# A change to a kernel

A Trainium2 kernel in Tile for eight cores. Each change is traced through the code before it is run; then its result is given, and at the end why.

## The inputs

From the reference program:

~~~python
kernel_name = 'mk_sandwich_d1_jaxref_r8_0d89ff'
~~~

The reference program's inputs, by name, type and shape, before any split over the cores:

~~~text
L0_attn_x: bfloat16 [16, 256, 128]
L0_attn_w_qkv: bfloat16 [128, 384]
L0_attn_w_out: bfloat16 [128, 128]
L0_attn_b_out: bfloat16 [128]
L0_ffn_ln1_w: bfloat16 [2, 128]
L0_ffn_ln1_b: bfloat16 [2, 128]
L0_ffn_ln2_w: bfloat16 [2, 128]
L0_ffn_ln2_b: bfloat16 [2, 128]
L0_ffn_wq: bfloat16 [2, 128, 128]
L0_ffn_wk: bfloat16 [2, 128, 128]
L0_ffn_wv: bfloat16 [2, 128, 128]
L0_ffn_wo: bfloat16 [2, 128, 128]
L0_ffn_bq: bfloat16 [2, 128]
L0_ffn_bk: bfloat16 [2, 128]
L0_ffn_bv: bfloat16 [2, 128]
L0_ffn_bo: bfloat16 [2, 128]
L0_ffn_gate_w: bfloat16 [2, 128, 8]
L0_ffn_gate_b: bfloat16 [2, 8]
L0_ffn_e_w1: bfloat16 [2, 8, 128, 512]
L0_ffn_e_b1: bfloat16 [2, 8, 512]
L0_ffn_e_w2: bfloat16 [2, 8, 512, 128]
L0_ffn_e_b2: bfloat16 [2, 8, 128]
~~~

## The kernel

This version passes the check below.

~~~python
import concourse.bass as bass
from concourse import mybir
ACT = mybir.ActivationFunctionType
ALU = mybir.AluOpType
AX = mybir.AxisListType
F32 = mybir.dt.float32
BF = mybir.dt.bfloat16
U32 = mybir.dt.uint32
ENG = mybir.EngineType
T = 256
D = 128
NE = 8
SCALE = 8.0 ** -0.5
SHIFT = 16.0
NEG = -30000.0
R_LO = 1e-36
R_HI = 1e30
RUN = {0: 256, 6: 480, 1: 512, 2: 704, 4: 864, 5: 960, 3: 1024}
NCOL = 1152
def input_shard_spec():
    return {"L0_attn_x": (("core_a", "core_b", "hbm"), None, None)}
def kernel(tc, ins, outs):
    nc = tc.nc
    out = outs[0]
    g = lambda n: ins["L0_ffn_" + n]
    with tc.sbuf_pool(name="const", bufs=1) as cp, \
         tc.sbuf_pool(name="work", bufs=2) as wp, \
         tc.sbuf_pool(name="res", bufs=1) as rp, \
         tc.psum_pool(name="psS", bufs=2) as psS, \
         tc.psum_pool(name="psP", bufs=1) as psP, \
         tc.psum_pool(name="psM", bufs=1) as psM:
        xb = []
        for s in range(2):
            t = cp.tile([128, 2, D], BF, name=f"xb{s}")
            (nc.sync, nc.scalar)[s].dma_start(out=t[:], in_=ins["L0_attn_x"][s].rearrange("(p b) d -> p b d", b=2))
            xb.append(t)
        def load(name, shape, src, dt=BF):
            t = cp.tile(shape, dt, name=name)
            nc.sync.dma_start(out=t[:], in_=src)
            return t
        wqkv = load("wqkv", [128, 384], ins["L0_attn_w_qkv"][:, :])
        brow = cp.tile([1, 3 * D + 16], BF, name="brow")
        nc.sync.dma_start(out=brow[:, 0:D], in_=ins["L0_attn_b_out"][:].unsqueeze(0))
        w_out = load("w_out", [128, D], ins["L0_attn_w_out"][:, :])
        rows = cp.tile([14, D], BF, name="rows")
        for i, n in enumerate(("ln1_w", "ln1_b", "ln2_w", "ln2_b", "bq", "bk", "bv")):
            nc.sync.dma_start(out=rows[2 * i:2 * i + 2, :], in_=g(n)[:, :])
        wl = {}
        for n in ("wq", "wk", "wv", "wo"):
            wl[n] = load(n, [128, 2, D], g(n)[:, :, :].rearrange("l d e -> d l e"))
        borow = load("borow", [1, 2 * D], g("bo")[:, :].rearrange("l d -> (l d)").unsqueeze(0))
        b1r = load("b1r", [16, 512], g("e_b1")[:, :, :].rearrange("l e f -> (l e) f"))
        gw = load("gw", [128, 2, NE], g("gate_w")[:, :, :].rearrange("l d e -> d l e"))
        nc.sync.dma_start(out=brow[:, 3 * D:], in_=g("gate_b")[:, :].rearrange("l d -> (l d)").unsqueeze(0))
        b2r = load("b2r", [1, 2, NE, D], g("e_b2")[:, :, :].unsqueeze(0))
        w1, w2 = [], []
        for l in range(2):
            a = cp.tile([128, NE, 512], BF, name=f"w1_{l}")
            b = cp.tile([128, NE, 4, D], BF, name=f"w2_{l}")
            for e0 in range(0, NE, 2):
                nc.sync.dma_start(out=a[:, e0:e0 + 2, :], in_=g("e_w1")[l, e0:e0 + 2].rearrange("e d f -> d e f"))
                nc.sync.dma_start(out=b[:, e0:e0 + 2], in_=g("e_w2")[l, e0:e0 + 2].rearrange("e (p c) d -> p e c d", c=4))
            w1.append(a)
            w2.append(b)
        ident = cp.tile([128, 128], BF, name="ident")
        nc.vector.memset(ident[:], 0.0)
        nc.gpsimd.affine_select(out=ident[:], in_=ident[:], pattern=[[-1, 128]], base=0,
                                channel_multiplier=1, compare_op=ALU.not_equal, fill=1.0)
        mhalf = cp.tile([128, 2], F32, name="mhalf")
        nc.vector.memset(mhalf[:], -0.5)
        cm1 = cp.tile([128, 32], BF, name="cm1")
        nc.vector.memset(cm1[:], 0.0)
        for q in range(4):
            v = cm1[32 * q:32 * q + 32]
            nc.gpsimd.affine_select(out=v, in_=v, pattern=[[1, 32]], base=0, channel_multiplier=-1,
                                    compare_op=ALU.is_ge, fill=NEG)
        ones = cp.tile([1, 128], BF, name="ones")
        nc.vector.memset(ones[:], 1.0)
        shiftc = cp.tile([128, 1], F32, name="shiftc")
        nc.vector.memset(shiftc[:], -SHIFT)
        def fold(name, n, view, axis):
            t = cp.tile([128, n], F32, name=name)
            nc.vector.tensor_reduce(t[:], view, axis=axis, op=ALU.add)
            return t
        jm = fold("jm", 4, ident[:].rearrange("p (g j f) -> p j g f", g=4, j=4), AX.XY)
        jmask = cp.tile([128, 8, 4, 32], BF, name="jmask")
        nc.vector.tensor_copy(jmask[:, 0], jm[:].unsqueeze(2).broadcast_to([128, 4, 32]))
        for n in (1, 2, 4):
            nc.vector.tensor_copy(jmask[:, n:2 * n], jmask[:, 0:n])
        rr = fold("rr", 32, ident[:].rearrange("p (q r) -> p r q", q=4), AX.X)
        ri = cp.tile([128, 4, 32], BF, name="ri")
        nc.vector.tensor_copy(ri[:], rr[:].unsqueeze(1).broadcast_to([128, 4, 32]))
        cm = cp.tile([128, 4, 32], BF, name="cm")
        nc.vector.tensor_copy(cm[:], cm1[:].unsqueeze(1).broadcast_to([128, 4, 32]))
        jr = fold("jr", 4, ident[:].rearrange("p (q r) -> p q r", q=4), AX.X)
        vblk = []
        for s in range(2):
            t = cp.tile([128, 32, 36], BF, name=f"vblk{s}")
            nc.vector.memset(t[:], 0.0)
            nc.vector.tensor_copy(t[:, :, 32:36], jr[:].unsqueeze(1).broadcast_to([128, 32, 4]))
            vblk.append(t[:].rearrange("p (i g) c -> p i g c", i=8))
        econ = cp.tile([128, 2], F32, name="econ")
        nc.vector.memset(econ[:], 2.718281828459045)
        onec = cp.tile([128, 1], BF, name="onec")
        nc.vector.memset(onec[:], 1.0)
        oner = cp.tile([1, 128], F32, name="oner")
        nc.vector.memset(oner[:], 1.0)
        iot = cp.tile([128, NE], F32, name="iot")
        nc.gpsimd.iota(iot[:], pattern=[[1, NE]], base=0, channel_multiplier=0, allow_small_or_imprecise_dtypes=True)
        rcall = cp.tile([128, 6, 32], F32, name="rcall")
        S_ = slice
        ppt = lambda shape, dt, name: psP.tile(shape, dt, name=name, tag="po", padded_shape=[128, 512] if len(shape) < 3 else [128, 2, 256])
        pmt = lambda shape, dt, name: psM.tile(shape, dt, name=name, tag="m")
        def moments(src, tag):
            st = wp.tile([128, 2, 6], F32, name="st", tag="st" + tag)
            mv = wp.tile([128, 2, 2], F32, name="mv", tag="mv" + tag)
            for b in range(2):
                nc.vector.bn_stats(st[:, b, :], src[:, b, :])
            for b in range(2):
                nc.vector.bn_aggr(mv[:, b, :], st[:, b, :])
            return mv
        def rsqrt(mv, tag, mul=1.0, add=1e-5):
            ve = wp.tile([128, 2], F32, name="ve", tag="ve" + tag)
            nc.vector.tensor_scalar(ve[:], mv[:, :, 1], mul, add, op0=ALU.mult, op1=ALU.add)
            rs = wp.tile([128, 2], F32, name="rs", tag="rs" + tag)
            nc.gpsimd.tensor_tensor(rs[:], ve[:], mhalf[:], op=ALU.pow)
            return rs
        def centered(src, mv, dt, tag):
            o = wp.tile([128, 2, D], dt, name="cen", tag="cen" + tag)
            for b in range(2):
                nc.vector.tensor_scalar(o[:, b, :], src[:, b, :], mv[:, b, 0:1], None, op0=ALU.subtract)
            return o
        def scaled(c, rs, tag):
            o = wp.tile([128, 2, D], BF, name="nrm", tag="nrm" + tag)
            for b in range(2):
                nc.vector.tensor_scalar(o[:, b, :], c[:, b, :], rs[:, b:b + 1], None, op0=ALU.mult)
            return o
        def transposed(xh, w, b, token_order, tag):
            p = pmt([128, 2, 128], BF, "pT")
            for k in range(2):
                nc.tensor.transpose(p[:, k, :], xh[:, k, :], ident[:])
            h = wp.tile([128, T], BF, name="hT", tag="hT" + tag)
            o = h[:].rearrange("d (p b) -> d b p", b=2) if token_order else h[:].rearrange("d (b p) -> d b p", b=2)
            if w is None:
                nc.vector.tensor_copy(o, p[:])
            else:
                nc.vector.tensor_scalar(o, p[:], w, b, op0=ALU.mult, op1=ALU.add)
            return h
        st8 = {}
        def keys_queries(s, hT, wq, wk, wv, bq, bk):
            pqk = pmt([128, 2, T], F32, "pqk")
            nc.tensor.matmul(pqk[:, 1, :], wk, hT[:], start=True, stop=True)
            nc.tensor.matmul(pqk[:, 0, :], wq, hT[:], start=True, stop=True)
            qT = wp.tile([128, T], BF, name="qT", tag=f"qT{s}")
            kT = wp.tile([128, T], BF, name="kT", tag=f"kT{s}")
            for o, p, c in ((kT, pqk[:, 1, :], bk), (qT, pqk[:, 0, :], bq)):
                if c is None:
                    nc.vector.tensor_copy(o[:], p)
                else:
                    nc.vector.tensor_scalar(o[:], p, c, None, op0=ALU.add)
            kb = wp.tile([128, 8, 4, 32], BF, name="kb", tag=f"kb{s}")
            kTb = kT[:].rearrange("d (i r) -> d i r", r=32).unsqueeze(2).broadcast_to([128, 8, 4, 32])
            for h in (S_(0, 4), S_(4, 8)):
                nc.vector.tensor_tensor(kb[:, h], kTb[:, h], jmask[:, h], op=ALU.mult)
            st8["qk", s] = qT, kb
            pv = pmt([128, 8, 32], F32, "pv")
            wvj = wv.rearrange("d (g j f) -> d j g f", j=4, f=8)
            for i in range(8):
                for j in range(4):
                    nc.tensor.matmul(pv[32 * j:32 * j + 32, i, :], hT[:, 32 * i:32 * i + 32], wvj[:, j],
                                     start=True, stop=True, skip_group_check=True)
            vc = wp.tile([128, 8, 4, 8], BF, name="vc", tag=f"vc{s}")
            nc.vector.tensor_copy(vc[:].rearrange("p i g f -> p (i g f)"), pv[:].rearrange("p i c -> p (i c)"))
            for j in range(4):
                r = S_(32 * j, 32 * j + 32)
                nc.gpsimd.tensor_copy(vblk[s][r, :, :, 8 * j:8 * j + 8], vc[r])
        def scores(s, q):
            qT, kb = st8["qk", s]
            r = S_(32 * q, 32 * q + 32)
            ps = psS.tile([128, 1536], F32, name="ps", tag="S")
            kbi = lambda i: kb[r, i].rearrange("p j r -> p (j r)")
            for h in (range(0, 4), range(4, 8)):
                nc.tensor.matmul(ps[:, 32 * h[0]:32 * h[0] + 128], ri[r].rearrange("p a b -> p (a b)"),
                                 cm[r].rearrange("p a b -> p (a b)"), start=True, stop=False, skip_group_check=True)
                for i in h:
                    nc.tensor.matmul(ps[:, 32 * i:32 * i + 32], kbi(i), qT[r, 32 * i:32 * i + 32],
                                     start=False, stop=True, skip_group_check=True)
                for i in h:
                    if i < 7:
                        n = T - 32 * (i + 1)
                        nc.tensor.matmul(ps[:, RUN[i]:RUN[i] + n], kbi(i), qT[r, 32 * (i + 1):T],
                                         start=True, stop=True, skip_group_check=True)
            return ps
        def probs(s, ps):
            pe = wp.tile([128, NCOL], BF, name="pe", tag="pe", bufs=4)
            nc.scalar.activation(pe[:], ps[:, 0:NCOL], ACT.Exp, bias=shiftc[:, 0:1], scale=SCALE)
            return pe
        def weighted(s, q, pe, po):
            for b in range(2):
                for i in range(4 * b + 4):
                    for c in range(4):
                        t = 4 * b + c
                        if t < i:
                            continue
                        k0 = 32 * i if t == i else RUN[i] + 32 * (t - i - 1)
                        nc.tensor.matmul(po[32 * c:32 * c + 32, b, q, :], pe[:, k0:k0 + 32], vblk[s][:, i, q, :],
                                         start=(i == 0), stop=(i == t), skip_group_check=True)
        def attend(s):
            ps = [scores(s, 0), scores(s, 1)]
            po = psP.tile([128, 2, 4, 36], F32, name="po", tag="po")
            for q in range(4):
                pe = probs(s, ps[q])
                if q < 2:
                    ps.append(scores(s, q + 2))
                weighted(s, q, pe, po)
            st8["po", s] = po
        def project(s, idx, wo, brow_ap):
            po = st8["po", s]
            rc = rcall[:, idx, :].rearrange("p (b g j) -> p b g j", b=2, g=4)
            nc.vector.reciprocal(rc, po[:, :, :, 32:36])
            o = wp.tile([128, 2, 4, 4, 8], BF, name="o", tag=f"o{s}")
            for b in range(2):
                nc.vector.tensor_tensor(o[:, b], po[:, b, :, 0:32].rearrange("p g (j f) -> p g j f", f=8),
                                        rc[:, b].unsqueeze(3).broadcast_to([128, 4, 4, 8]), op=ALU.mult)
            p = pmt([128, 2, 128], BF, "poT")
            for b in range(2):
                nc.tensor.transpose(p[:, b, :], o[:, b].rearrange("p g j f -> p (g j f)"), ident[:])
            oT = wp.tile([128, T], BF, name="oT", tag=f"oT{s}")
            nc.vector.tensor_copy(oT[:], p[:].rearrange("d b p -> d (b p)"))
            pj = pmt([128, 2, D], F32, "pj")
            for b in range(2):
                nc.tensor.matmul(pj[:, b, :], ones[:], brow_ap, start=True, stop=False)
                nc.tensor.matmul(pj[:, b, :], oT[:, b::2], wo, start=False, stop=True)
            return pj
        res = {}
        def first_pre(s):
            mv = moments(xb[s], f"x{s}")
            rs = rsqrt(mv, f"x{s}")
            xh = scaled(centered(xb[s], mv, BF, f"x{s}"), rs, f"x{s}")
            hT = transposed(xh, None, None, True, f"{s}")
            keys_queries(s, hT, wqkv[:, 0:128], wqkv[:, 128:256], wqkv[:, 256:384], None, None)
        def first_post(s):
            pj = project(s, s, w_out[:], brow[:, 0:D])
            mv = moments(pj, f"a{s}")
            rs = rsqrt(mv, f"a{s}")
            xs = rp.tile([128, 2, D], F32, name=f"xs_{s}")
            for b in range(2):
                nc.vector.scalar_tensor_tensor(xs[:, b, :], pj[:, b, :], rs[:, b:b + 1], xb[s][:, b, :],
                                               op0=ALU.mult, op1=ALU.add)
            mu = moments(xs, f"u{s}")
            rc = rsqrt(mu, f"v{s}", 1.0 + 1e-5, 1e-10)
            ru = rsqrt(mu, f"w{s}")
            xc = centered(xs, mu, F32, f"u{s}")
            xh = scaled(xc, rc, f"u{s}")
            u = rp.tile([128, 2, D], F32, name=f"u0_{s}")
            for b in range(2):
                nc.gpsimd.tensor_scalar(u[:, b, :], xc[:, b, :], ru[:, b:b + 1], None, op0=ALU.mult)
            off = wp.tile([128, 2], F32, name="off", tag=f"off{s}")
            nc.gpsimd.tensor_tensor(off[:], mv[:, :, 0], rs[:], op=ALU.mult)
            x1 = rp.tile([128, 2, D], F32, name=f"x1_{s}")
            for b in range(2):
                nc.gpsimd.tensor_scalar(x1[:, b, :], xs[:, b, :], off[:, b:b + 1], None, op0=ALU.subtract)
            res["x1", s], res["u", s], res["xh", s] = x1, u, xh
        def layer_pre(s, l):
            if l == 0:
                xh = res["xh", s]
            else:
                u = res["u", s]
                mv = moments(u, f"l{s}")
                rs = rsqrt(mv, f"l{s}")
                xh = scaled(centered(u, mv, BF, f"l{s}"), rs, f"l{s}")
            hT = transposed(xh, col("ln1_w", l), col("ln1_b", l), True, f"{s}")
            keys_queries(s, hT, wl["wq"][:, l, :], wl["wk"][:, l, :], wl["wv"][:, l, :], col("bq", l), col("bk", l))
        def layer_post(s, l):
            u = res["u", s]
            pj = project(s, 2 + 2 * l + s, wl["wo"][:, l, :], brow[:, D * (1 + l):D * (2 + l)])
            u2 = rp.tile([128, 2, D], F32, name=f"u{2 * l + 1}_{s}")
            nc.vector.tensor_tensor(u2[:], pj[:], u[:], op=ALU.add)
            res["u", s] = u2
        def pre_moe(s, l):
            u = res["u", s]
            mv = moments(u, f"l{s}")
            rs = rsqrt(mv, f"l{s}")
            xh = scaled(centered(u, mv, BF, f"l{s}"), rs, f"l{s}")
            hT = transposed(xh, col("ln2_w", l), col("ln2_b", l), False, f"m{s}")
            res["xh", s], res["hT", s] = xh, hT
        cols = cp.tile([128, 14], F32, name="cols")
        col = lambda n, l: cols[:, {"ln1_w": 0, "ln1_b": 2, "ln2_w": 4, "ln2_b": 6, "bq": 8, "bk": 10}[n] + l:][:, 0:1]
        b1t = cp.tile([128, 4, 2, NE], F32, name="b1t")
        gw32 = cp.tile([128, NE], F32, name="gw32")
        def prepare():
            pt = pmt([128, 64], BF, "pt")
            nc.tensor.transpose(pt[:, 0:14], rows[:], ident[0:14, 0:14])
            nc.vector.tensor_copy(cols[:], pt[:, 0:14])
            bvc = cp.tile([128, 2], BF, name="bvc")
            nc.vector.tensor_copy(bvc[:], pt[:, 12:14])
            pb = pmt([1, 2 * D], F32, "pb")
            for l in range(2):
                nc.tensor.matmul(pb[:, l * D:(l + 1) * D], bvc[:, l:l + 1], wl["wo"][:, l, :], start=True, stop=True)
            nc.vector.tensor_tensor(brow[0:1, D:3 * D], pb[:], borow[:], op=ALU.add)
            pt = pmt([128, 64], BF, "pt")
            for c in range(4):
                nc.tensor.transpose(pt[:, 16 * c:16 * c + 16], b1r[:, c::4], ident[0:16, 0:16])
            nc.vector.tensor_copy(b1t[:].rearrange("p c l e -> p (c l e)"), pt[:])
            nc.vector.tensor_copy(gw32[:], gw[:, 1, :])
        def token_gate(s):
            hT = res["hT", s]
            pg = pmt([128, 2, NE], F32, "pg")
            for b in range(2):
                nc.tensor.matmul(pg[:, b, :], hT[:, 128 * b:128 * b + 128], gw[:, 0, :], start=True, stop=False)
                nc.tensor.matmul(pg[:, b, :], ones[:], brow[:, 3 * D:3 * D + 8], start=False, stop=True)
            lg = wp.tile([128, 2, NE], F32, name="lg", tag="lg")
            nc.vector.tensor_copy(lg[:], pg[:])
            mx = wp.tile([128, 2, 8], F32, name="mx", tag="mx")
            ix = wp.tile([128, 2, 8], U32, name="ix", tag="ix")
            for b in range(2):
                nc.vector.max(mx[:, b, :], lg[:, b, :])
                nc.vector.max_index(ix[:, b, :], mx[:, b, :], lg[:, b, :])
            xf = wp.tile([128, 2, 2], F32, name="xf", tag="xf")
            nc.vector.tensor_copy(xf[:], ix[:, :, 0:2])
            ww = wp.tile([128, 2, 2], F32, name="ww", tag="ww")
            top2(ww[:, :, 0], ww[:, :, 1], mx[:, :, 0], mx[:, :, 1], 128, 2)
            cw = wp.tile([128, 2, NE], F32, name="cw", tag=f"cw{s}")
            t2 = wp.tile([128, 2, NE], F32, name="t2", tag="t2")
            for b in range(2):
                nc.vector.tensor_scalar(cw[:, b, :], iot[:], xf[:, b, 0:1], ww[:, b, 0:1],
                                        op0=ALU.is_equal, op1=ALU.mult)
                nc.vector.tensor_scalar(t2[:, b, :], iot[:], xf[:, b, 1:2], ww[:, b, 1:2],
                                        op0=ALU.is_equal, op1=ALU.mult)
            nc.vector.tensor_tensor(cw[:], cw[:], t2[:], op=ALU.add)
            res["cw", s] = cw
        def top2(wa, wb, va, vb_, p, n):
            d = wp.tile([p, n], F32, name="d", tag=f"d{p}")
            nc.vector.tensor_tensor(d[:], vb_, va, op=ALU.subtract)
            ex = wp.tile([p, n], F32, name="ex", tag=f"ex{p}")
            nc.gpsimd.tensor_tensor(ex[:], econ[0:p, 0:n], d[:], op=ALU.pow)
            dn = wp.tile([p, n], F32, name="dn", tag=f"dn{p}")
            nc.vector.tensor_scalar(dn[:], ex[:], 1.0, None, op0=ALU.add)
            nc.vector.reciprocal(wa, dn[:])
            nc.vector.tensor_tensor(wb, ex[:], wa, op=ALU.mult)
        def expert_up(s, w1e, bias):
            hT = res["hT", s]
            pu = psS.tile([128, 4, T], F32, name="pu", tag="S", padded_shape=[128, 6, T])
            gt = wp.tile([128, 4, T], BF, name="gt", tag="gt", bufs=3)
            for c in range(4):
                nc.tensor.matmul(pu[:, c, :], w1e(c), hT[:], start=True, stop=True)
                nc.scalar.activation(gt[:, c, :], pu[:, c, :], ACT.Gelu, bias=bias(c))
            return gt
        def expert_down(s, n, gt, w2e, b2e, weights):
            py = (pmt if n % 2 else ppt)([128, 2, D], F32, "py")
            for b in range(2):
                nc.tensor.matmul(py[:, b, :], ones[:], b2e, start=True, stop=False)
                for c in range(4):
                    nc.tensor.matmul(py[:, b, :], gt[:, c, 128 * b:128 * b + 128], w2e(c), start=False, stop=(c == 3))
            u = res["u", s]
            acc = wp.tile([128, 2, D], F32, name="acc", tag=f"acc{s}")
            for b in range(2):
                nc.vector.scalar_tensor_tensor(acc[:, b, :], py[:, b, :], weights(b), u[:, b, :],
                                               op0=ALU.mult, op1=ALU.add)
            res["u", s] = acc
        def pipelined(ups, downs):
            gts = [ups[0]()]
            for n, down in enumerate(downs):
                if n + 1 < len(ups):
                    gts.append(ups[n + 1]())
                down(n, gts[n])
        def token_up(s, e):
            return expert_up(s, lambda c: w1[0][:, e, c::4], lambda c: b1t[:, c, 0, e:e + 1])
        def token_down(s, e, n, gt):
            cw = res["cw", s]
            expert_down(s, n, gt, lambda c: w2[0][:, e, c, :], b2r[:, 0, e, :], lambda b: cw[:, b, e:e + 1])
        def seq_gate(s):
            xh = res["xh", s]
            pm = pmt([128, 1], F32, "pm")
            for b in range(2):
                nc.tensor.matmul(pm[:], xh[:, b, :], onec[:], start=(b == 0), stop=(b == 1))
            hm = wp.tile([128, 1], F32, name="hm", tag="hm")
            nc.vector.tensor_scalar(hm[:], pm[:], 1.0 / T, None, op0=ALU.mult)
            nc.vector.tensor_scalar(hm[:], hm[:], col("ln2_w", 1), col("ln2_b", 1), op0=ALU.mult, op1=ALU.add)
            pl = pmt([1, NE], F32, "pl")
            nc.tensor.matmul(pl[:], hm[:], gw32[:], start=True, stop=True)
            lg = wp.tile([1, NE], F32, name="slg", tag="slg")
            nc.vector.tensor_tensor(lg[:], pl[:], brow[0:1, 3 * D + 8:], op=ALU.add)
            mx = wp.tile([1, 8], F32, name="smx", tag="smx")
            ix = wp.tile([1, 8], U32, name="six", tag=f"six{s}")
            nc.vector.max(mx[:], lg[:])
            nc.vector.max_index(ix[:], mx[:], lg[:])
            regs = [nc.values_load(ix[0:1, k:k + 1], engines=[ENG.PE], min_val=0, max_val=NE - 1) for k in range(2)]
            pk = wp.tile([1, 18], F32, name="pk", tag="pk")
            top2(pk[:, 0:1], pk[:, 1:2], mx[:, 0:1], mx[:, 1:2], 1, 1)
            xf = wp.tile([1, 2], F32, name="sxf", tag="sxf")
            nc.vector.tensor_copy(xf[:], ix[:, 0:2])
            for k in range(2):
                nc.vector.tensor_scalar(pk[:, 2 + 8 * k:10 + 8 * k], iot[0:1, :], xf[:, k:k + 1], None, op0=ALU.is_equal)
            pp = pmt([128, 18], F32, "pp")
            nc.tensor.matmul(pp[:], oner[:], pk[:], start=True, stop=True)
            pks = wp.tile([128, 18], F32, name="pks", tag=f"pks{s}")
            nc.vector.tensor_copy(pks[:], pp[:])
            b1s = wp.tile([128, 2, 4], F32, name="b1s", tag=f"b1s{s}")
            tm = wp.tile([128, 4, NE], F32, name="tm", tag="tm")
            for k in range(2):
                nc.vector.tensor_tensor(tm[:], b1t[:, :, 1, :],
                                        pks[:, 2 + 8 * k:10 + 8 * k].unsqueeze(1).broadcast_to([128, 4, NE]), op=ALU.mult)
                nc.vector.tensor_reduce(b1s[:, k, :], tm[:], axis=AX.X, op=ALU.add)
            res["sg", s] = regs, pks, b1s
        def seq_up(s, k):
            regs, pks, b1s = res["sg", s]
            w1f = w1[1][:].rearrange("d e (p c) -> d c e p", c=4)
            return expert_up(s, lambda c: w1f[:, c, bass.ds(regs[k], 1), :].rearrange("d a p -> d (a p)"),
                             lambda c: b1s[:, k, c:c + 1])
        def seq_down(s, k, n, gt):
            regs, pks, b1s = res["sg", s]
            e = regs[k]
            expert_down(s, n, gt, lambda c: w2[1][:, bass.ds(e, 1), c, :].rearrange("p a d -> p (a d)"),
                        b2r[:, 1, bass.ds(e, 1), :].rearrange("p a d -> p (a d)"), lambda b: pks[:, k:k + 1])
        def final(s):
            u, x1 = res["u", s], res["x1", s]
            mv = moments(u, f"l{s}")
            rs = rsqrt(mv, f"l{s}")
            n = centered(u, mv, F32, f"a{s}")
            y = rp.tile([128, 2, D], BF, name=f"y{s}")
            for b in range(2):
                nc.vector.scalar_tensor_tensor(y[:, b, :], n[:, b, :], rs[:, b:b + 1], x1[:, b, :],
                                               op0=ALU.mult, op1=ALU.add)
            every = rp.tile([128, 8, 2 * D], BF, name=f"every{s}")
            with tc.collective(replica_groups=[list(range(8))], shared_outs=[every[:]], sems=1) as cc:
                (recv,) = cc.sems
                cc.remote_dma_broadcast_einops(every[:], y[:].rearrange("p b d -> p (b d)"), remote_sem=recv, repeat="R p f -> S p R f")
                cc.wait_inc(recv, 16, acquire=[every[:]])
            nc.sync.dma_start(out=out[:, :, :].rearrange("(r s) (p b) d -> s p r (b d)", s=2, b=2)[s], in_=every[:])
        first_pre(0)
        first_pre(1)
        attend(0)
        prepare()
        first_post(0)
        layer_pre(0, 0)
        attend(1)
        first_post(1)
        layer_pre(1, 0)
        attend(0)
        layer_post(0, 0)
        pre_moe(0, 0)
        token_gate(0)
        attend(1)
        layer_post(1, 0)
        pre_moe(1, 0)
        token_gate(1)
        todo = [(s, e) for s in range(2) for e in range(NE)]
        def down_then(s, e):
            def go(n, gt):
                token_down(s, e, n, gt)
                if s == 0 and e == NE - 1:
                    layer_pre(0, 1)
            return go
        pipelined([lambda s=s, e=e: token_up(s, e) for s, e in todo], [down_then(s, e) for s, e in todo])
        layer_pre(1, 1)
        attend(0)
        layer_post(0, 1)
        pre_moe(0, 1)
        seq_gate(0)
        attend(1)
        layer_post(1, 1)
        pre_moe(1, 1)
        seq_gate(1)
        for s in range(2):
            pipelined([lambda k=k: seq_up(s, k) for k in range(2)],
                      [lambda n, gt, k=k: seq_down(s, k, n, gt) for k in range(2)])
            final(s)
~~~

## The check

Each version is built for the chip and then run in the instruction-level simulator with its race detector on. The run must end, and the outputs must be finite and agree with the reference within bounds. A version can fail by a data race, a semaphore race, a deadlock, NaN or inf, wrong values, a read of memory that it has not written, or a refusal by the build. The simulator fills memory that was never written with NaN and refuses most reads of bytes that still belong to an earlier tile. Tile gives a tile its slot at its first write; tiles of one tag take their slots in the order in which the code first writes them, while other ready work may be reordered; a deadlock over slots is found when the kernel is built.

## Change 1, to the kernel above

~~~diff
--- before.py
+++ after.py
@@ -39,29 +39,37 @@
             nc.sync.dma_start(out=t[:], in_=src)
             return t
         wqkv = load("wqkv", [128, 384], ins["L0_attn_w_qkv"][:, :])
-        brow = cp.tile([1, 3 * D + 16], BF, name="brow")
-        nc.sync.dma_start(out=brow[:, 0:D], in_=ins["L0_attn_b_out"][:].unsqueeze(0))
-        w_out = load("w_out", [128, D], ins["L0_attn_w_out"][:, :])
         rows = cp.tile([14, D], BF, name="rows")
-        for i, n in enumerate(("ln1_w", "ln1_b", "ln2_w", "ln2_b", "bq", "bk", "bv")):
-            nc.sync.dma_start(out=rows[2 * i:2 * i + 2, :], in_=g(n)[:, :])
-        wl = {}
-        for n in ("wq", "wk", "wv", "wo"):
-            wl[n] = load(n, [128, 2, D], g(n)[:, :, :].rearrange("l d e -> d l e"))
-        borow = load("borow", [1, 2 * D], g("bo")[:, :].rearrange("l d -> (l d)").unsqueeze(0))
-        b1r = load("b1r", [16, 512], g("e_b1")[:, :, :].rearrange("l e f -> (l e) f"))
-        gw = load("gw", [128, 2, NE], g("gate_w")[:, :, :].rearrange("l d e -> d l e"))
-        nc.sync.dma_start(out=brow[:, 3 * D:], in_=g("gate_b")[:, :].rearrange("l d -> (l d)").unsqueeze(0))
-        b2r = load("b2r", [1, 2, NE, D], g("e_b2")[:, :, :].unsqueeze(0))
+        for i, n in enumerate(("ln1_w", "ln1_b", "ln2_w", "ln2_b", "bq", "bv")):
+            (nc.scalar if i % 2 else nc.sync).dma_start(out=rows[2 * i:2 * i + 2, :], in_=g(n)[:, :])
         w1, w2 = [], []
         for l in range(2):
-            a = cp.tile([128, NE, 512], BF, name=f"w1_{l}")
-            b = cp.tile([128, NE, 4, D], BF, name=f"w2_{l}")
+            w1.append(cp.tile([128, NE, 512], BF, name=f"w1_{l}"))
+            w2.append(cp.tile([128, NE, 4, D], BF, name=f"w2_{l}"))
+        def load_w1(l):
             for e0 in range(0, NE, 2):
-                nc.sync.dma_start(out=a[:, e0:e0 + 2, :], in_=g("e_w1")[l, e0:e0 + 2].rearrange("e d f -> d e f"))
-                nc.sync.dma_start(out=b[:, e0:e0 + 2], in_=g("e_w2")[l, e0:e0 + 2].rearrange("e (p c) d -> p e c d", c=4))
-            w1.append(a)
-            w2.append(b)
+                nc.sync.dma_start(out=w1[l][:, e0:e0 + 2, :], in_=g("e_w1")[l, e0:e0 + 2].rearrange("e d f -> d e f"))
+        def load_w2(l):
+            for e0 in range(0, NE, 2):
+                nc.sync.dma_start(out=w2[l][:, e0:e0 + 2], in_=g("e_w2")[l, e0:e0 + 2].rearrange("e (p c) d -> p e c d", c=4))
+        load_w1(0)
+        brow = cp.tile([1, 3, 2, D], BF, name="brow")
+        for k in range(2):
+            nc.sync.dma_start(out=brow[:, 0, k, :], in_=ins["L0_attn_b_out"][:].unsqueeze(0))
+        w_out = load("w_out", [128, D], ins["L0_attn_w_out"][:, :])
+        b1row = load("b1row", [1, NE, 512], g("e_b1")[0:1, :, :])
+        gw = load("gw", [128, 2, NE], g("gate_w")[:, :, :].rearrange("l d e -> d l e"))
+        gbrow = load("gbrow", [1, 2, NE], g("gate_b")[:, :].unsqueeze(0))
+        wl = cp.tile([128, 2, 4, D], BF, name="wl")
+        for i, n in enumerate(("wq", "wk", "wv", "wo")):
+            nc.sync.dma_start(out=wl[:, :, i, :], in_=g(n)[:, :, :].rearrange("l d e -> d l e"))
+        borow = load("borow", [1, 2, D], g("bo")[:, :].unsqueeze(0))
+        b2e = load("b2e", [NE, D], g("e_b2")[0, :, :])
+        load_w2(0)
+        b1r = load("b1r", [NE, 512], g("e_b1")[1, :, :])
+        b2r = load("b2r", [1, NE, D], g("e_b2")[1:2, :, :])
+        load_w1(1)
+        load_w2(1)
         ident = cp.tile([128, 128], BF, name="ident")
         nc.vector.memset(ident[:], 0.0)
         nc.gpsimd.affine_select(out=ident[:], in_=ident[:], pattern=[[-1, 128]], base=0,
@@ -78,27 +86,17 @@
         nc.vector.memset(ones[:], 1.0)
         shiftc = cp.tile([128, 1], F32, name="shiftc")
         nc.vector.memset(shiftc[:], -SHIFT)
+        identr = cp.tile([128, 128], BF, name="identr")
+        nc.gpsimd.affine_select(out=identr[:], in_=ident[:], pattern=[[0, 128]], base=-127,
+                                channel_multiplier=1, compare_op=ALU.not_equal, fill=-1.0)
+        nc.vector.memset(identr[:, 127:128], 0.0)
+        e127 = cp.tile([1, 128], BF, name="e127")
+        nc.vector.memset(e127[:], 0.0)
+        nc.vector.memset(e127[:, 127:128], 1.0)
         def fold(name, n, view, axis):
             t = cp.tile([128, n], F32, name=name)
             nc.vector.tensor_reduce(t[:], view, axis=axis, op=ALU.add)
             return t
-        jm = fold("jm", 4, ident[:].rearrange("p (g j f) -> p j g f", g=4, j=4), AX.XY)
-        jmask = cp.tile([128, 8, 4, 32], BF, name="jmask")
-        nc.vector.tensor_copy(jmask[:, 0], jm[:].unsqueeze(2).broadcast_to([128, 4, 32]))
-        for n in (1, 2, 4):
-            nc.vector.tensor_copy(jmask[:, n:2 * n], jmask[:, 0:n])
-        rr = fold("rr", 32, ident[:].rearrange("p (q r) -> p r q", q=4), AX.X)
-        ri = cp.tile([128, 4, 32], BF, name="ri")
-        nc.vector.tensor_copy(ri[:], rr[:].unsqueeze(1).broadcast_to([128, 4, 32]))
-        cm = cp.tile([128, 4, 32], BF, name="cm")
-        nc.vector.tensor_copy(cm[:], cm1[:].unsqueeze(1).broadcast_to([128, 4, 32]))
-        jr = fold("jr", 4, ident[:].rearrange("p (q r) -> p q r", q=4), AX.X)
-        vblk = []
-        for s in range(2):
-            t = cp.tile([128, 32, 36], BF, name=f"vblk{s}")
-            nc.vector.memset(t[:], 0.0)
-            nc.vector.tensor_copy(t[:, :, 32:36], jr[:].unsqueeze(1).broadcast_to([128, 32, 4]))
-            vblk.append(t[:].rearrange("p (i g) c -> p i g c", i=8))
         econ = cp.tile([128, 2], F32, name="econ")
         nc.vector.memset(econ[:], 2.718281828459045)
         onec = cp.tile([128, 1], BF, name="onec")
@@ -108,6 +106,26 @@
         iot = cp.tile([128, NE], F32, name="iot")
         nc.gpsimd.iota(iot[:], pattern=[[1, NE]], base=0, channel_multiplier=0, allow_small_or_imprecise_dtypes=True)
         rcall = cp.tile([128, 6, 32], F32, name="rcall")
+        jmask = cp.tile([128, 8, 4, 32], BF, name="jmask")
+        ri = cp.tile([128, 4, 32], BF, name="ri")
+        cm = cp.tile([128, 4, 32], BF, name="cm")
+        vblk_t = [cp.tile([128, 32, 36], BF, name=f"vblk{s}") for s in range(2)]
+        vblk = [t[:].rearrange("p (i g) c -> p i g c", i=8) for t in vblk_t]
+        hTm = [cp.tile([128, T], BF, name=f"hTm{s}") for s in range(2)]
+        def attention_constants():
+            jm = fold("jm", 4, ident[:].rearrange("p (g j f) -> p j g f", g=4, j=4), AX.XY)
+            nc.vector.tensor_copy(jmask[:, 0], jm[:].unsqueeze(2).broadcast_to([128, 4, 32]))
+            for n in (1, 2, 4):
+                nc.vector.tensor_copy(jmask[:, n:2 * n], jmask[:, 0:n])
+            rr = fold("rr", 32, ident[:].rearrange("p (q r) -> p r q", q=4), AX.X)
+            nc.vector.tensor_copy(ri[:], rr[:].unsqueeze(1).broadcast_to([128, 4, 32]))
+            nc.vector.tensor_copy(cm[:], cm1[:].unsqueeze(1).broadcast_to([128, 4, 32]))
+            jr = fold("jr", 4, ident[:].rearrange("p (q r) -> p q r", q=4), AX.X)
+            for t in vblk_t:
+                nc.vector.memset(t[:], 0.0)
+                nc.vector.tensor_copy(t[:, :, 32:36], jr[:].unsqueeze(1).broadcast_to([128, 32, 4]))
+            for t in hTm:
+                nc.vector.memset(t[96:128, :], 1.0)
         S_ = slice
         ppt = lambda shape, dt, name: psP.tile(shape, dt, name=name, tag="po", padded_shape=[128, 512] if len(shape) < 3 else [128, 2, 256])
         pmt = lambda shape, dt, name: psM.tile(shape, dt, name=name, tag="m")
@@ -135,29 +153,32 @@
             for b in range(2):
                 nc.vector.tensor_scalar(o[:, b, :], c[:, b, :], rs[:, b:b + 1], None, op0=ALU.mult)
             return o
-        def transposed(xh, w, b, token_order, tag):
-            p = pmt([128, 2, 128], BF, "pT")
+        def transposed(xh, tag, out=None, w=None, b=None):
+            p = pmt([128, T], BF, "pT")
             for k in range(2):
-                nc.tensor.transpose(p[:, k, :], xh[:, k, :], ident[:])
-            h = wp.tile([128, T], BF, name="hT", tag="hT" + tag)
-            o = h[:].rearrange("d (p b) -> d b p", b=2) if token_order else h[:].rearrange("d (b p) -> d b p", b=2)
+                nc.tensor.transpose(p[:, 128 * k:128 * k + 128], xh[:, k, :], ident[:])
+            h = wp.tile([128, T], BF, name="hT", tag="hT" + tag)[:] if out is None else out
             if w is None:
-                nc.vector.tensor_copy(o, p[:])
+                nc.vector.tensor_copy(h, p[0:h.shape[0], :])
             else:
-                nc.vector.tensor_scalar(o, p[:], w, b, op0=ALU.mult, op1=ALU.add)
+                nc.vector.tensor_scalar(h, p[:], w, b, op0=ALU.mult, op1=ALU.add)
             return h
         st8 = {}
-        def keys_queries(s, hT, wq, wk, wv, bq, bk):
+        def keys_queries(s, hT, wq, wk, wv, bq):
             pqk = pmt([128, 2, T], F32, "pqk")
-            nc.tensor.matmul(pqk[:, 1, :], wk, hT[:], start=True, stop=True)
-            nc.tensor.matmul(pqk[:, 0, :], wq, hT[:], start=True, stop=True)
+            nc.tensor.matmul(pqk[:, 1, :], wk, hT, start=True, stop=True)
+            nc.tensor.matmul(pqk[:, 0, :], wq, hT, start=True, stop=True)
+            ht = wp.tile([128, T], BF, name="ht", tag=f"ht{s}")
             qT = wp.tile([128, T], BF, name="qT", tag=f"qT{s}")
             kT = wp.tile([128, T], BF, name="kT", tag=f"kT{s}")
-            for o, p, c in ((kT, pqk[:, 1, :], bk), (qT, pqk[:, 0, :], bq)):
-                if c is None:
-                    nc.vector.tensor_copy(o[:], p)
-                else:
-                    nc.vector.tensor_scalar(o[:], p, c, None, op0=ALU.add)
+            order = lambda t: t[:].rearrange("d (p b) -> d b p", b=2)
+            pairs = lambda a: a.rearrange("d (b p) -> d b p", b=2)
+            nc.gpsimd.tensor_copy(order(ht), pairs(hT))
+            nc.vector.tensor_copy(order(kT), pairs(pqk[:, 1, :]))
+            if bq is None:
+                nc.scalar.copy(order(qT), pairs(pqk[:, 0, :]))
+            else:
+                nc.scalar.activation(order(qT), pairs(pqk[:, 0, :]), ACT.Identity, bias=bq)
             kb = wp.tile([128, 8, 4, 32], BF, name="kb", tag=f"kb{s}")
             kTb = kT[:].rearrange("d (i r) -> d i r", r=32).unsqueeze(2).broadcast_to([128, 8, 4, 32])
             for h in (S_(0, 4), S_(4, 8)):
@@ -167,7 +188,7 @@
             wvj = wv.rearrange("d (g j f) -> d j g f", j=4, f=8)
             for i in range(8):
                 for j in range(4):
-                    nc.tensor.matmul(pv[32 * j:32 * j + 32, i, :], hT[:, 32 * i:32 * i + 32], wvj[:, j],
+                    nc.tensor.matmul(pv[32 * j:32 * j + 32, i, :], ht[:, 32 * i:32 * i + 32], wvj[:, j],
                                      start=True, stop=True, skip_group_check=True)
             vc = wp.tile([128, 8, 4, 8], BF, name="vc", tag=f"vc{s}")
             nc.vector.tensor_copy(vc[:].rearrange("p i g f -> p (i g f)"), pv[:].rearrange("p i c -> p (i c)"))
@@ -180,8 +201,8 @@
             ps = psS.tile([128, 1536], F32, name="ps", tag="S")
             kbi = lambda i: kb[r, i].rearrange("p j r -> p (j r)")
             for h in (range(0, 4), range(4, 8)):
-                nc.tensor.matmul(ps[:, 32 * h[0]:32 * h[0] + 128], ri[r].rearrange("p a b -> p (a b)"),
-                                 cm[r].rearrange("p a b -> p (a b)"), start=True, stop=False, skip_group_check=True)
+                nc.tensor.matmul(ps[:, 32 * h[0]:32 * h[0] + 128], ri[:].rearrange("p a b -> p (a b)"),
+                                 cm[:].rearrange("p a b -> p (a b)"), start=True, stop=False, skip_group_check=True)
                 for i in h:
                     nc.tensor.matmul(ps[:, 32 * i:32 * i + 32], kbi(i), qT[r, 32 * i:32 * i + 32],
                                      start=False, stop=True, skip_group_check=True)
@@ -228,19 +249,20 @@
             oT = wp.tile([128, T], BF, name="oT", tag=f"oT{s}")
             nc.vector.tensor_copy(oT[:], p[:].rearrange("d b p -> d (b p)"))
             pj = pmt([128, 2, D], F32, "pj")
-            for b in range(2):
-                nc.tensor.matmul(pj[:, b, :], ones[:], brow_ap, start=True, stop=False)
-                nc.tensor.matmul(pj[:, b, :], oT[:, b::2], wo, start=False, stop=True)
+            nc.tensor.matmul(pj[:].rearrange("p b d -> p (b d)"), ones[:], brow_ap.rearrange("p b d -> p (b d)"),
+                             start=True, stop=False, skip_group_check=True)
+            for b in range(2):
+                nc.tensor.matmul(pj[:, b, :], oT[:, b::2], wo, start=False, stop=True, skip_group_check=True)
             return pj
         res = {}
         def first_pre(s):
             mv = moments(xb[s], f"x{s}")
             rs = rsqrt(mv, f"x{s}")
             xh = scaled(centered(xb[s], mv, BF, f"x{s}"), rs, f"x{s}")
-            hT = transposed(xh, None, None, True, f"{s}")
-            keys_queries(s, hT, wqkv[:, 0:128], wqkv[:, 128:256], wqkv[:, 256:384], None, None)
+            hT = transposed(xh, f"{s}")
+            keys_queries(s, hT, wqkv[:, 0:128], wqkv[:, 128:256], wqkv[:, 256:384], None)
         def first_post(s):
-            pj = project(s, s, w_out[:], brow[:, 0:D])
+            pj = project(s, s, w_out[:], brow[:, 0])
             mv = moments(pj, f"a{s}")
             rs = rsqrt(mv, f"a{s}")
             xs = rp.tile([128, 2, D], F32, name=f"xs_{s}")
@@ -269,11 +291,11 @@
                 mv = moments(u, f"l{s}")
                 rs = rsqrt(mv, f"l{s}")
                 xh = scaled(centered(u, mv, BF, f"l{s}"), rs, f"l{s}")
-            hT = transposed(xh, col("ln1_w", l), col("ln1_b", l), True, f"{s}")
-            keys_queries(s, hT, wl["wq"][:, l, :], wl["wk"][:, l, :], wl["wv"][:, l, :], col("bq", l), col("bk", l))
+            hT = transposed(xh, f"{s}")
+            keys_queries(s, hT, wf[:, l, 0, :], wf[:, l, 1, :], wf[:, l, 2, :], bqc[:, l:l + 1])
         def layer_post(s, l):
             u = res["u", s]
-            pj = project(s, 2 + 2 * l + s, wl["wo"][:, l, :], brow[:, D * (1 + l):D * (2 + l)])
+            pj = project(s, 2 + 2 * l + s, wl[:, l, 3, :], brow[:, 1 + l])
             u2 = rp.tile([128, 2, D], F32, name=f"u{2 * l + 1}_{s}")
             nc.vector.tensor_tensor(u2[:], pj[:], u[:], op=ALU.add)
             res["u", s] = u2
@@ -282,33 +304,70 @@
             mv = moments(u, f"l{s}")
             rs = rsqrt(mv, f"l{s}")
             xh = scaled(centered(u, mv, BF, f"l{s}"), rs, f"l{s}")
-            hT = transposed(xh, col("ln2_w", l), col("ln2_b", l), False, f"m{s}")
-            res["xh", s], res["hT", s] = xh, hT
+            if l == 0:
+                transposed(xh, "", out=hTm[s][0:127, :])
+                res["hT", s] = hTm[s][:]
+            else:
+                res["hT", s] = transposed(xh, f"m{s}", None, col("ln2_w", l), col("ln2_b", l))
+            res["xh", s] = xh
         cols = cp.tile([128, 14], F32, name="cols")
-        col = lambda n, l: cols[:, {"ln1_w": 0, "ln1_b": 2, "ln2_w": 4, "ln2_b": 6, "bq": 8, "bk": 10}[n] + l:][:, 0:1]
-        b1t = cp.tile([128, 4, 2, NE], F32, name="b1t")
+        col = lambda n, l: cols[:, {"ln1_w": 0, "ln1_b": 2, "ln2_w": 4, "ln2_b": 6, "bq": 8, "bv": 10}[n] + l:][:, 0:1]
+        colb = cp.tile([128, 14], BF, name="colb")
+        b1t = cp.tile([128, 4, NE], F32, name="b1t")
         gw32 = cp.tile([128, NE], F32, name="gw32")
+        wf = cp.tile([128, 2, 3, D], BF, name="wf")
+        bqc = cp.tile([128, 2], F32, name="bqc")
+        w1f = cp.tile([128, NE, 512], BF, name="w1f")
+        gwf = cp.tile([128, NE], BF, name="gwf")
+        def prepare_moe():
+            pt = pmt([128, 14], BF, "pt")
+            nc.tensor.transpose(pt[:, 0:12], rows[0:12, :], ident[0:12, 0:12])
+            nc.vector.tensor_copy(cols[:, 0:12], pt[:, 0:12])
+            nc.vector.tensor_copy(colb[:, 0:12], pt[:, 0:12])
+            m = cp.tile([128, 128], BF, name="mfold")
+            nc.vector.tensor_scalar(m[:], identr[:], col("ln2_w", 0), None, op0=ALU.mult)
+            nc.vector.tensor_copy(m[:, 127:128], colb[:, 6:7])
+            pg = pmt([128, NE], F32, "pgw")
+            nc.tensor.matmul(pg[:], m[:], gw[:, 0, :], start=True, stop=False)
+            nc.tensor.matmul(pg[:], e127[:], gbrow[:, 0, :], start=False, stop=True)
+            nc.vector.tensor_copy(gwf[:], pg[:])
+            for e0 in range(0, NE, 3):
+                pw = psS.tile([128, 3, 512], F32, name="pw", tag="S")
+                for e in range(e0, min(e0 + 3, NE)):
+                    nc.tensor.matmul(pw[:, e - e0, :], m[:], w1[0][:, e, :], start=True, stop=False)
+                    nc.tensor.matmul(pw[:, e - e0, :], e127[:], b1row[:, e, :], start=False, stop=True)
+                for e in range(e0, min(e0 + 3, NE)):
+                    if e % 3 == 2:
+                        nc.vector.tensor_copy(w1f[:, e, :], pw[:, e - e0, :])
+                    else:
+                        nc.scalar.copy(w1f[:, e, :], pw[:, e - e0, :])
         def prepare():
-            pt = pmt([128, 64], BF, "pt")
-            nc.tensor.transpose(pt[:, 0:14], rows[:], ident[0:14, 0:14])
-            nc.vector.tensor_copy(cols[:], pt[:, 0:14])
+            for l in range(2):
+                nc.vector.tensor_scalar(wf[:, l].rearrange("p a d -> p (a d)"), wl[:, l, 0:3, :].rearrange("p a d -> p (a d)"),
+                                        col("ln1_w", l), None, op0=ALU.mult)
+            pb = pmt([128, 4], F32, "pb")
+            for i in range(2):
+                for l in range(2):
+                    nc.tensor.matmul(pb[:, 2 * i + l:2 * i + l + 1], wl[:, l, 2 * i, :], colb[:, 2 + l:3 + l], start=True, stop=True)
+            nc.vector.tensor_tensor(bqc[:], pb[:, 0:2], cols[:, 8:10], op=ALU.add)
             bvc = cp.tile([128, 2], BF, name="bvc")
-            nc.vector.tensor_copy(bvc[:], pt[:, 12:14])
-            pb = pmt([1, 2 * D], F32, "pb")
+            nc.vector.tensor_tensor(bvc[:], pb[:, 2:4], cols[:, 10:12], op=ALU.add)
+            pb = pmt([1, 2, D], F32, "pb")
             for l in range(2):
-                nc.tensor.matmul(pb[:, l * D:(l + 1) * D], bvc[:, l:l + 1], wl["wo"][:, l, :], start=True, stop=True)
-            nc.vector.tensor_tensor(brow[0:1, D:3 * D], pb[:], borow[:], op=ALU.add)
-            pt = pmt([128, 64], BF, "pt")
+                nc.tensor.matmul(pb[:, l, :], bvc[:, l:l + 1], wl[:, l, 3, :], start=True, stop=True)
+            for l in range(2):
+                nc.vector.tensor_tensor(brow[:, 1 + l], pb[:, l, :].unsqueeze(1).broadcast_to([1, 2, D]),
+                                        borow[:, l, :].unsqueeze(1).broadcast_to([1, 2, D]), op=ALU.add)
+            pt = pmt([128, 4, NE], BF, "pt")
             for c in range(4):
-                nc.tensor.transpose(pt[:, 16 * c:16 * c + 16], b1r[:, c::4], ident[0:16, 0:16])
-            nc.vector.tensor_copy(b1t[:].rearrange("p c l e -> p (c l e)"), pt[:])
+                nc.tensor.transpose(pt[:, c, :], b1r[:, c::4], ident[0:NE, 0:NE])
+            nc.vector.tensor_copy(b1t[:], pt[:])
             nc.vector.tensor_copy(gw32[:], gw[:, 1, :])
         def token_gate(s):
             hT = res["hT", s]
             pg = pmt([128, 2, NE], F32, "pg")
             for b in range(2):
-                nc.tensor.matmul(pg[:, b, :], hT[:, 128 * b:128 * b + 128], gw[:, 0, :], start=True, stop=False)
-                nc.tensor.matmul(pg[:, b, :], ones[:], brow[:, 3 * D:3 * D + 8], start=False, stop=True)
+                nc.tensor.matmul(pg[:, b, :], hT[:, 128 * b:128 * b + 128], gwf[:], start=True, stop=True)
             lg = wp.tile([128, 2, NE], F32, name="lg", tag="lg")
             nc.vector.tensor_copy(lg[:], pg[:])
             mx = wp.tile([128, 2, 8], F32, name="mx", tag="mx")
@@ -328,7 +387,22 @@
                 nc.vector.tensor_scalar(t2[:, b, :], iot[:], xf[:, b, 1:2], ww[:, b, 1:2],
                                         op0=ALU.is_equal, op1=ALU.mult)
             nc.vector.tensor_tensor(cw[:], cw[:], t2[:], op=ALU.add)
-            res["cw", s] = cw
+            cwb = wp.tile([128, 2, NE], BF, name="cwb", tag="cwb")
+            nc.vector.tensor_copy(cwb[:], cw[:])
+            res["cw", s], res["cwb", s] = cw, cwb
+        def token_bias(s):
+            cwb, u = res["cwb", s], res["u", s]
+            pt = pmt([NE, 2, 128], BF, "pcw")
+            for b in range(2):
+                nc.tensor.transpose(pt[:, b, :], cwb[:, b, :], ident[:])
+            cwT = wp.tile([NE, 2, 128], BF, name="cwT", tag="cwT")
+            nc.vector.tensor_copy(cwT[:], pt[:])
+            pb = pmt([128, 2, D], F32, "pb2")
+            for b in range(2):
+                nc.tensor.matmul(pb[:, b, :], cwT[:, b, :], b2e[:], start=True, stop=True)
+            acc = wp.tile([128, 2, D], F32, name="acc", tag=f"acc{s}")
+            nc.vector.tensor_tensor(acc[:], pb[:], u[:], op=ALU.add)
+            res["u", s] = acc
         def top2(wa, wb, va, vb_, p, n):
             d = wp.tile([p, n], F32, name="d", tag=f"d{p}")
             nc.vector.tensor_tensor(d[:], vb_, va, op=ALU.subtract)
@@ -343,15 +417,21 @@
             pu = psS.tile([128, 4, T], F32, name="pu", tag="S", padded_shape=[128, 6, T])
             gt = wp.tile([128, 4, T], BF, name="gt", tag="gt", bufs=3)
             for c in range(4):
-                nc.tensor.matmul(pu[:, c, :], w1e(c), hT[:], start=True, stop=True)
-                nc.scalar.activation(gt[:, c, :], pu[:, c, :], ACT.Gelu, bias=bias(c))
+                nc.tensor.matmul(pu[:, c, :], w1e(c), hT, start=True, stop=True)
+            if bias is None:
+                nc.scalar.activation(gt[:], pu[:], ACT.Gelu)
+            else:
+                for c in range(4):
+                    nc.scalar.activation(gt[:, c, :], pu[:, c, :], ACT.Gelu, bias=bias(c))
             return gt
-        def expert_down(s, n, gt, w2e, b2e, weights):
+        def expert_down(s, n, gt, w2e, b2, weights):
             py = (pmt if n % 2 else ppt)([128, 2, D], F32, "py")
             for b in range(2):
-                nc.tensor.matmul(py[:, b, :], ones[:], b2e, start=True, stop=False)
                 for c in range(4):
-                    nc.tensor.matmul(py[:, b, :], gt[:, c, 128 * b:128 * b + 128], w2e(c), start=False, stop=(c == 3))
+                    nc.tensor.matmul(py[:, b, :], gt[:, c, 128 * b:128 * b + 128], w2e(c), start=(c == 0),
+                                     stop=(c == 3 and b2 is None))
+                if b2 is not None:
+                    nc.tensor.matmul(py[:, b, :], ones[:], b2, start=False, stop=True)
             u = res["u", s]
             acc = wp.tile([128, 2, D], F32, name="acc", tag=f"acc{s}")
             for b in range(2):
@@ -365,10 +445,10 @@
                     gts.append(ups[n + 1]())
                 down(n, gts[n])
         def token_up(s, e):
-            return expert_up(s, lambda c: w1[0][:, e, c::4], lambda c: b1t[:, c, 0, e:e + 1])
+            return expert_up(s, lambda c: w1f[:, e, c::4], None)
         def token_down(s, e, n, gt):
             cw = res["cw", s]
-            expert_down(s, n, gt, lambda c: w2[0][:, e, c, :], b2r[:, 0, e, :], lambda b: cw[:, b, e:e + 1])
+            expert_down(s, n, gt, lambda c: w2[0][:, e, c, :], None, lambda b: cw[:, b, e:e + 1])
         def seq_gate(s):
             xh = res["xh", s]
             pm = pmt([128, 1], F32, "pm")
@@ -380,7 +460,7 @@
             pl = pmt([1, NE], F32, "pl")
             nc.tensor.matmul(pl[:], hm[:], gw32[:], start=True, stop=True)
             lg = wp.tile([1, NE], F32, name="slg", tag="slg")
-            nc.vector.tensor_tensor(lg[:], pl[:], brow[0:1, 3 * D + 8:], op=ALU.add)
+            nc.vector.tensor_tensor(lg[:], pl[:], gbrow[:, 1, :], op=ALU.add)
             mx = wp.tile([1, 8], F32, name="smx", tag="smx")
             ix = wp.tile([1, 8], U32, name="six", tag=f"six{s}")
             nc.vector.max(mx[:], lg[:])
@@ -399,20 +479,20 @@
             b1s = wp.tile([128, 2, 4], F32, name="b1s", tag=f"b1s{s}")
             tm = wp.tile([128, 4, NE], F32, name="tm", tag="tm")
             for k in range(2):
-                nc.vector.tensor_tensor(tm[:], b1t[:, :, 1, :],
+                nc.vector.tensor_tensor(tm[:], b1t[:],
                                         pks[:, 2 + 8 * k:10 + 8 * k].unsqueeze(1).broadcast_to([128, 4, NE]), op=ALU.mult)
                 nc.vector.tensor_reduce(b1s[:, k, :], tm[:], axis=AX.X, op=ALU.add)
             res["sg", s] = regs, pks, b1s
         def seq_up(s, k):
             regs, pks, b1s = res["sg", s]
-            w1f = w1[1][:].rearrange("d e (p c) -> d c e p", c=4)
-            return expert_up(s, lambda c: w1f[:, c, bass.ds(regs[k], 1), :].rearrange("d a p -> d (a p)"),
+            w1c = w1[1][:].rearrange("d e (p c) -> d c e p", c=4)
+            return expert_up(s, lambda c: w1c[:, c, bass.ds(regs[k], 1), :].rearrange("d a p -> d (a p)"),
                              lambda c: b1s[:, k, c:c + 1])
         def seq_down(s, k, n, gt):
             regs, pks, b1s = res["sg", s]
             e = regs[k]
             expert_down(s, n, gt, lambda c: w2[1][:, bass.ds(e, 1), c, :].rearrange("p a d -> p (a d)"),
-                        b2r[:, 1, bass.ds(e, 1), :].rearrange("p a d -> p (a d)"), lambda b: pks[:, k:k + 1])
+                        b2r[:, bass.ds(e, 1), :].rearrange("p a d -> p (a d)"), lambda b: pks[:, k:k + 1])
         def final(s):
             u, x1 = res["u", s], res["x1", s]
             mv = moments(u, f"l{s}")
@@ -429,7 +509,9 @@
                 cc.wait_inc(recv, 16, acquire=[every[:]])
             nc.sync.dma_start(out=out[:, :, :].rearrange("(r s) (p b) d -> s p r (b d)", s=2, b=2)[s], in_=every[:])
         first_pre(0)
+        attention_constants()
         first_pre(1)
+        prepare_moe()
         attend(0)
         prepare()
         first_post(0)
@@ -448,6 +530,8 @@
         todo = [(s, e) for s in range(2) for e in range(NE)]
         def down_then(s, e):
             def go(n, gt):
+                if e == 4:
+                    token_bias(s)
                 token_down(s, e, n, gt)
                 if s == 0 and e == NE - 1:
                     layer_pre(0, 1)
~~~

### Trace

1. Hunks, in order.
 - Loads: `rows` drops "bk" and alternates sync and scalar queues. `w1`/`w2` are loaded by functions. `brow` becomes [1,3,2,D]. New: `b1row`, `gbrow`, a merged `wl`, `b2e`. `b1r` and `b2r` hold only layer 1.
 - Constants: `identr` and `e127` are added. The fills of `jmask`, `ri`, `cm` and `vblk`, plus `hTm`, move into `attention_constants()`.
 - `transposed` yields b-major columns. `keys_queries` reorders into `ht`, `kT`, `qT`.
 - `scores` uses all 128 partitions of `ri`/`cm`. `project` adds its bias in one matmul.
 - `layer_pre`, `layer_post`, `pre_moe`: folded weights `wf`, `bqc`, `hTm`.
 - `prepare_moe` is new (tags "m" and "S"); `prepare` is rewritten.
 - `token_gate`, `token_bias`, `expert_up`, `expert_down`, `token_up`, `token_down`, `seq_*`: folded biases.
 - Call order: `first_pre(0)`, `attention_constants()`, `first_pre(1)`, `prepare_moe()`, `attend(0)`; `token_bias(s)` at e == 4.

2. Are all rows read also written? The loop writes rows 2i..2i+1 for i = 0..5, which is 0..11. `nc.tensor.transpose(pt[:, 0:12], rows[0:12, :], ident[0:12, 0:12])` reads the same range, and `cols[:, 0:12]` and `colb[:, 0:12]` take it. The highest read is "bv" at 10 + 1 = 11. Closed.

3. Is dropping bk legal? q·bk and the K part from ln1_b are constant per query and head, and they cancel when `project` divides by the sum in columns 32:36. Closed, given that the exponent stays in range.

4. Is `identr` right? `base=-127, channel_multiplier=1` gives zero only at p = 127, so row 127 becomes -1; column 127 is then cleared. Scaled by ln2_w, column m < 127 holds w_m at row m and -w_127 at row 127; column 127 takes ln2_b. With `hTm` row 127 equal to 1 and a centred x, whose entries sum to zero up to rounding, output row m is w_m·W_m - w_127·W_127 and row 127 is b·W plus the bias brought in by `e127`. The algebra holds. bf16 rounding in x_127 is of the order of the rounding already in the sum.

5. PSUM space: `pw` [128,3,512] F32 is 6144 bytes, three banks, matching `ps` [128,1536]. Two slots of three, plus one "po" and one "m", make eight. In `prepare_moe` e0 = 0, 3, 6; the last trip writes and reads only e = 6, 7. Vector reads bank 2 of the slot (e % 3 == 2) while Scalar reads 0 and 1; the Trainium skill's PSUM page says that different banks do not collide. Closed.

6. Does `pqk` invite a collision? Vector reads half 1 and Scalar reads half 0 of one 2 KiB bank. Tile orders two engines on one bank of one tensor. Closed.

7. Does the column order survive? `transposed` writes column 128b + p. `order(kT)` is "(p b) -> b p", so token 2p + b receives column 128b + p, and `ht` feeds the V matmuls the same way. Closed.

8. Does `scores` keep its mask? With 128 partitions, sum over k of ri[k,m]·cm[k,n] is four copies of one value: 0 stays 0 and -30000 becomes -120000, and the exponential is zero either way. Closed.

9. Who writes `jmask` before its first read? The old code filled it inline, ahead of every call. Now the tile is made by `jmask = cp.tile([128, 8, 4, 32], BF, name="jmask")`, and the only writes are inside `attention_constants()`: `nc.vector.tensor_copy(jmask[:, 0], jm[:]...)` and the doubling copies for n = 1, 2, 4. The main sequence is `first_pre(0)`, then `attention_constants()`. `first_pre(0)` ends in `keys_queries(s, hT, wqkv[:, 0:128], ...)`, which issues `nc.vector.tensor_tensor(kb[:, h], kTb[:, h], jmask[:, h], op=ALU.mult)` for h = 0:4 and 4:8.
 Could a dependency move the fill ahead? Tile takes dependencies from the order of tracing: the read is traced first and the fill second, so the pair is a write after a read, which holds the fill back. At the first trip `jmask` has no writer and no slot from a first write. All 8·4·32 = 1024 elements per partition are read unwritten. The suspicion stands.

10. The same question for `vblk`. In `first_pre(0)`, `nc.gpsimd.tensor_copy(vblk[s][r, :, :, 8 * j:8 * j + 8], vc[r])` fills s = 0. Then `attention_constants()` runs `nc.vector.memset(t[:], 0.0)` over both tiles, erasing the V blocks of s = 0. For s = 1 the fill precedes `first_pre(1)`, which is sound. So the first `attend(0)` would also weigh zeros. This second fault comes from the same call order and would appear later, as wrong values.

11. Are `ri`, `cm` and `hTm` affected? `scores` first runs in `attend(0)`, and `hTm` is first used by `pre_moe(0, 0)`; both come after the fill. `nc.vector.memset(t[96:128, :], 1.0)` precedes the copy to rows 0..126, so row 127 stays 1. Closed.

12. `prepare`: `pb[:, 2 * i + l]` places wq in columns 0:2 and wv in 2:4, matching `cols[:, 8:10]` and `cols[:, 10:12]`. `brow[:, 1 + l]` is filled from `pb` and `borow` before `layer_post`. `cols` is written in `prepare_moe()`, called before `prepare()`. Closed.

13. `token_bias(s)` at e == 4: `pt` and `pb` take tag "m" in turn after earlier `py` tiles are read, and `acc` chains through `res["u", s]`, read before its two slots come round again. `cwb` has one writer per s, and its tag has two slots. No cycle appears.

14. Weighing: step 9 is certain on every schedule and comes in the first projection of the kernel; step 10 is certain too but later. If the build lets the read through, the bytes are NaN fill read as operands, so the first complaint should be the unwritten read rather than a final comparison. The forecast is a read of memory never written.

Verdict before the run: it reads memory that it has not written, or goes out of bounds (chance of passing: 2 in 100).

### Result

The version read memory that it had not written, or went out of bounds.

~~~text
concourse.bass_interp.WorkerFailure: Worker process crashed during simulation: 1 (exit code 1), 2 (exit code 1), 3 (exit code 1), 4 (exit code 1), 5 (exit code 1), 6 (exit code 1), 7 (exit code 1), 8 (exit code 1)
Worker 1 raised RuntimeError: Attempt to read data for sbuf tensor jmask_211 (id: 36) accessed memory that's uninitialized
(The other workers' errors are in this exception's `raised`, and on stderr.)
~~~

## Trying a fix

Step 9 found it: the message's jmask_211 (id: 36), reported by Worker 1, is the tile that first_pre(0) reads before attention_constants() fills it. The fill must be traced before both first_pre calls; swapping the two calls also cures the vblk erasure of step 10.

~~~diff
--- before.py
+++ after.py
@@ -509,6 +509,6 @@
                 cc.wait_inc(recv, 16, acquire=[every[:]])
             nc.sync.dma_start(out=out[:, :, :].rearrange("(r s) (p b) d -> s p r (b d)", s=2, b=2)[s], in_=every[:])
+        attention_constants()
         first_pre(0)
-        attention_constants()
         first_pre(1)
         prepare_moe()
~~~

With the swap, jmask has writers before both kb products, and both vblk memsets precede the V copies, so slot 0 keeps its V blocks. The fill needs only ident and cm1, made earlier. No tile, byte or PSUM slot is added. What remains is anything the early stop hid: the folded weights in bf16, above all gwf, may shift logits enough to change a top-two choice. The algebra of the folds holds, so a pass is likely. Chance of passing: 88 in 100.

The patched version passed the check.

The pass confirms that filling `jmask` first closes the fault; the patched version was not run on a chip. The swap cures the order. The `vblk` order is mended in the code too, but no run tested that alone. It gives up placing the fills behind `first_pre(0)` in the trace; moving only the `jmask` and `vblk` fills forward would leave those of `ri`, `cm` and `hTm` there.

## Why change 1 failed

The deciding rule is the check's: memory must be written before it is read. Tile takes dependencies from the order of tracing, so a write traced later cannot serve an earlier read. Before the change the inline fills stood above every call.

The values would be wrong on a chip too: by the code, `kb` for s = 0 would be built from whatever the SBUF bytes held. Not run on a chip.

The trace in hindsight. The forecast of a read of memory never written was right. Step 9 decided it, by setting the call order against the place of the only writes. Its count of 8·4·32 = 1024 elements per partition is correct, read as two halves of 512.

Step 10 named a second fault, which the code supports and which no run reached. The patched version does not have it, since both memsets now come before either copy of V blocks.

Step 8's -120000 is only nominal: `cm1` and `cm` are BF tiles, in which -30000 rounds to -29952, so four copies sum to -119808; the exponential is zero all the same. Step 3 rested partly on an assumption, "given that the exponent stays in range"; the pass of the patched version, which also drops bk, settles that for the test's inputs in the simulator.

To carry over. When inline constant fills are moved into a function, list every helper called before that function and check whether any reads, or partly fills, a tile that the function writes.
